# A change to a kernel

A Trainium2 kernel in Tile. Each change is traced through the code before it is run; then its result is given, and at the end why.

## The inputs

From the reference program:

~~~python
kernel_name = 'mk_conv_preact_d4_conv_nchw16_f64d04'
~~~

The reference program's inputs, by name, type and shape:

~~~text
x: float32 [16, 16, 256, 256]
L0_conv_weight: float32 [16, 16, 3, 3]
L1_conv_filter_w: float32 [16, 16, 5]
L2_conv_ty: float32 [1, 256]
L2_conv_tx: float32 [1, 256]
L2_conv_weights_pole1: complex64 [16, 16, 4]
L2_conv_weights_pole2: complex64 [16, 16, 4]
L2_conv_weights_residue: complex64 [16, 16, 4, 4]
L3_conv_weight_int8: float32 [16, 16, 3, 3]
L3_conv_scale_weight: float32 [16]
L3_conv_bias: float32 [16]
~~~

## The kernel

This version passes the check below. Parts that the changes do not touch are left out, as marked.

~~~python
from contextlib import ExitStack
import numpy as np
import concourse.bass as bass
import concourse.tile as tile
from concourse import bass_isa, mybir
from concourse._compat import with_exitstack
F32 = mybir.dt.float32
BF16 = mybir.dt.bfloat16
AF = mybir.ActivationFunctionType
ALU = mybir.AluOpType
AX = mybir.AxisListType
PSUM = bass.MemoryType.PSUM
DRAM = bass.MemoryType.DRAM
P = 128
C = 16
S = 8
R = 32
RC = 8
N = 256
NX = 129
NP = 4
KP = C * NP
ROUND = 12582912.0
TWO_PI = float(np.float32(2.0 * np.pi))
BELOW_TWO_PI = 6.283185
# ... lines 26 to 31 left out
    def cos(a, b):
        return np.cos(2.0 * np.pi * (np.outer(a, b) % N) / N)
    def sin(a, b):
        return np.sin(2.0 * np.pi * (np.outer(a, b) % N) / N)
# ... lines 36 to 81 left out
    at, where, cols = 0, {}, []
# ... lines 83 to 90 left out
CONST, ROWS, WHERE = constants()
def bc(ap, axis, count):
    ap = ap.unsqueeze(axis)
    shape = list(ap.shape)
    shape[axis] = count
    return ap.to_broadcast(shape)
@with_exitstack
def layers(ctx, tc, x, w0, w1, w3, sw, bias, ty, tx, p1a, p1b, p1c, p2a, p2b, p2c, resa, resb,
           const, rows, out):
    nc = tc.nc
    B = x.shape[0]
    BK = B * C
    BG = 4
    dram = ctx.enter_context(tc.tile_pool(name="dram", bufs=1, space=DRAM))
    x2d = [dram.tile([C, N, N], F32, tag=f"x2d{b}", name=f"x2d{b}") for b in range(B)]
    x3d = [dram.tile([C, N, N], F32, tag=f"x3d{b}", name=f"x3d{b}") for b in range(B)]
    alphad = dram.tile([N, 2, 2, 8, B // BG, NX, BG], F32, tag="alphad", name="alphad")
    mixd = dram.tile([N // 2, 4, C, 2, 2, B, 32], F32, tag="mixd", name="mixd")
    keep = ctx.enter_context(tc.tile_pool(name="keep", bufs=1))
    small = ctx.enter_context(tc.tile_pool(name="small", bufs=4))
    def table(pool, name):
        at, n = WHERE[name]
        t = pool.tile([P, n], F32, tag=f"c_{name}", name=f"c_{name}")
        nc.sync.dma_start(t, const[:, at : at + n])
        return t
    def tt(eng, o, a, b, op):
        eng.tensor_tensor(o, a, b, op)
    V, Q = nc.vector, nc.gpsimd
    MUL, ADD, SUB = ALU.mult, ALU.add, ALU.subtract
    strip = table(keep, "strip").rearrange("p (m s) -> p m s", s=S)
    bc2 = keep.tile([P, B, 8, 2], F32, tag="bc2", name="bc2")
    so = keep.tile([P, 1], F32, tag="so", name="so")
    bi = keep.tile([P, 1], F32, tag="bi", name="bi")
    nc.sync.dma_start(so, sw)
    nc.sync.dma_start(bi, bias)
    def rsqrt(pool, dst, var, shape):
        s = pool.tile(shape, F32, tag="rs_s", name="rs_s")
        r = pool.tile(shape, F32, tag="rs_r", name="rs_r")
        nc.scalar.activation(s, var, AF.Sqrt)
        V.reciprocal(r, s)
        tt(V, r, r, var, MUL)
        tt(V, r, r, s, ADD)
        V.tensor_scalar(r, r, 0.5, None, MUL)
        V.reciprocal(dst, r)
    def strip_weights(pool, src, taps, dtype, name, parts):
        raw = pool.tile([P, taps, C], F32, tag=f"{name}r", name=f"{name}r")
        nc.sync.dma_start(raw, src)
        n = sum(c for _, _, c, _ in parts)
        w = pool.tile([P, n, P], dtype, tag=name, name=name)
        for to, frm, count, m in parts:
            for i in range(count):
                tt(Q, w[:, to + i, :].rearrange("p (o s) -> p o s", s=S), bc(raw[:, frm + i, :], 2, S),
                   bc(strip[:, m, :], 1, C), MUL)
        return w
    def taps3x3(w, flip):
        taps = []
        for dy in (0, -1, 1):
            for dx in (0, -1, 1):
                ky, kx = (1 - dy, 1 - dx) if flip else (1 + dy, 1 + dx)
                far = None if dy == 0 else w[:, (9 if dy < 0 else 12) + kx, :]
                taps.append((dy, dx, w[:, 3 * ky + kx, :], far))
        return taps
    def conv(psum, v, taps, done):
        for t in range(R // 2):
            ps = psum.tile([P, 2, N], F32, tag="ps_c", name="ps_c")
# ... lines 156 to 168 left out
    def by_strip(d):
        return d.rearrange("c (s r) w -> (c s) r w", s=S)
    SL = 32
    CH = 4
    SC = SL // CH
    W1 = 264
    U = N + 3
    def by_slot(d, r, s0, n):
        return d.rearrange("c (y s r) w -> (c y) s r w", y=2, r=4)[:, s0 : s0 + n, r, :]
    quads = [slice(32 * r, 32 * r + 32) for r in range(4)]
    halves = [slice(0, 64), slice(64, 128)]
    with ExitStack() as es:
        wp = es.enter_context(tc.tile_pool(name="a_w", bufs=1))
        xp = es.enter_context(tc.tile_pool(name="a_x", bufs=2 * CH))
        op = es.enter_context(tc.tile_pool(name="a_o", bufs=3))
        sp = es.enter_context(tc.tile_pool(name="a_s", bufs=2))
        cp = es.enter_context(tc.tile_pool(name="a_c", bufs=4))
        ps_0 = es.enter_context(tc.tile_pool(name="a_ps_0", bufs=3, space=PSUM))
        ps_1 = es.enter_context(tc.tile_pool(name="a_ps_1", bufs=2, space=PSUM))
        ps_s = es.enter_context(tc.tile_pool(name="a_ps_s", bufs=1, space=PSUM))
        group, first, ones = table(wp, "group4"), table(wp, "first"), table(wp, "ones")
        wt0 = wp.tile([P, 12, 64], F32, tag="wt0", name="wt0")
        nc.sync.dma_start(wt0, w0)
        wt1 = wp.tile([P, 6 * 64], F32, tag="wt1", name="wt1")
        nc.sync.dma_start(wt1, w1)
        va, vb = (wp.tile([P, SL, N + 2], F32, tag=k, name=k) for k in ("va", "vb"))
        v1 = wp.tile([P, (SL + 1) * W1 + 8], F32, tag="v1", name="v1")
# ... lines 196 to 198 left out
        def cell(n, name):
            return cp.tile([P, n], F32, tag=name, name=name)
        class Chain:
            def __init__(self):
                self.mv = cell(6, "mv")
                self.m3 = self.mv.rearrange("p (k m) -> p k m", m=2)
                Q.memset(self.mv, 0.0)
            def take(self, k, st, pads=None):
                mv = self.m3[:, k, :]
                V.bn_aggr(mv, st.rearrange("p a b -> p (a b)"))
                if pads is not None:
                    f = U / N
                    d, e = cell(1, "pd"), cell(1, "pe")
                    Q.tensor_scalar(d, mv[:, 0:1], pads, None, SUB)
                    tt(Q, e, d, d, MUL)
                    Q.tensor_scalar(mv[:, 0:1], d, f, pads, MUL, ADD)
                    Q.tensor_scalar(e, e, 1.0 - f, mv[:, 1:2], MUL, ADD)
                    Q.tensor_scalar(mv[:, 1:2], e, f, None, MUL)
            def means(self):
                ps = ps_s.tile([P, 16], F32, tag="ps_gn", name="ps_gn")
                nc.tensor.matmul(ps[:, 0:6], lhsT=group, rhs=self.mv, start=True, stop=True)
                gm = self.gm = cell(6, "gm")
                V.tensor_copy(gm, ps[:, 0:6])
                self.g3 = gm.rearrange("p (k m) -> p k m", m=2)
                self.d, self.nm = cell(3, "gd"), cell(3, "nm")
                tt(Q, self.d, self.m3[:, :, 0], self.g3[:, :, 0], SUB)
                tt(Q, self.d, self.d, self.d, MUL)
                Q.tensor_scalar(self.nm, self.g3[:, :, 0], -1.0, None, MUL)
            def spreads(self):
                ps = ps_s.tile([P, 16], F32, tag="ps_gn", name="ps_gn2")
                nc.tensor.matmul(ps[:, 0:3], lhsT=group, rhs=self.d, start=True, stop=True)
                self.var, self.s = cell(3, "gv"), cell(3, "sq")
                V.scalar_tensor_tensor(self.var, ps[:, 0:3], 1e-5, self.g3[:, :, 1], ADD, ADD)
                nc.scalar.activation(self.s, self.var, AF.Sqrt)
            def roots(self):
                r, self.rs, self.bias = cell(3, "rr"), cell(3, "rs"), cell(1, "bi")
                V.reciprocal(r, self.s)
                tt(V, r, r, self.var, MUL)
                tt(V, r, r, self.s, ADD)
                V.tensor_scalar(r, r, 0.5, None, MUL)
                V.reciprocal(self.rs, r)
                tt(V, self.bias, self.nm[:, 0:1], self.rs[:, 0:1], MUL)
            def select(self):
                rn = cell(2, "rn")
                Q.tensor_copy(rn[:, 0:1], self.rs[:, 2:3])
                Q.tensor_scalar(rn[:, 1:2], self.nm[:, 2:3], 2.0, None, MUL)
                self.sel = cp.tile([P, 8, 2], F32, tag="sel", name="sel")
                tt(Q, self.sel, bc(rn, 1, 8), bc(first, 2, 2), MUL)
            def to_all(self, b):
                ps = ps_s.tile([P, 16], F32, tag="ps_gn", name="ps_b")
                nc.tensor.matmul(ps, lhsT=ones, rhs=self.sel.rearrange("p a b -> p (a b)"), start=True, stop=True)
                V.tensor_copy(bc2[:, b, :, :].rearrange("p a b -> p (a b)"), ps)
        class Sample:
            pass
        def new_sample(b):
            o = Sample()
            o.b, o.xt, o.outs = b, [None] * CH, []
            o.st0, o.st1 = (sp.tile([P, SL // 2, 6], F32, tag=k, name=f"{k}_{b}") for k in ("st0", "st1"))
            return o
        def load(o, c):
            o.xt[c] = xp.tile([P, SC, N], F32, tag="xt", name=f"xt{o.b}_{c}")
            for r in range(4):
                nc.sync.dma_start(o.xt[c][quads[r]], by_slot(x[o.b], r, SC * c, SC))
        def see(o, c, part):
            for t in range(2 * part, 2 * part + 2):
                V.bn_stats(o.st0[:, SC // 2 * c + t, :], o.xt[c][:, 2 * t : 2 * t + 2, :].rearrange("p a b -> p (a b)"))
        def windows(o, g, c):
            def act(rows_, slots, src):
                scale, bias = g.rs[rows_, 0:1], g.bias[rows_]
                nc.scalar.activation(va[rows_, slots, 1 : 1 + N], src, AF.Identity, bias=bias, scale=scale)
                for to, frm in ((0, N - 1), (1 + N, 0)):
                    Q.tensor_scalar(va[rows_, slots, to : to + 1], src[:, :, frm : frm + 1], scale, bias, MUL, ADD)
# ... lines 271 to 275 left out
            yield
            n = SC if c + 1 < CH else SC - 1
            act(q3, slice(s0 + 1, s0 + 1 + n), o.xt[c][q3, 0:n, :])
            yield
            nc.sync.dma_start(vb[32:96, s0 : s0 + SC, :], va[32:96, s0 : s0 + SC, :])
            lo = max(s0, 1)
            for q_ in (quads[0], q3):
                nc.sync.dma_start(vb[q_, lo - 1 : s0 + SC - 1, :], va[q_, lo : s0 + SC, :])
                if c == 0:
                    nc.sync.dma_start(vb[q_, SL - 1 : SL, :], va[q_, 0:1, :])
            yield
        def layer0(o, t):
            ps = ps_0.tile([P, 2, N], F32, tag="ps_0", name="ps_0")
            for j in range(3):
                for h, (v, edge) in enumerate(((va, 0), (vb, SL - 1))):
# ... lines 291 to 293 left out
                    for k, (lo, hi, w) in enumerate(work):
                        nc.tensor.matmul(ps[halves[h], lo:hi, :], lhsT=wt0[:, w, :],
                                         rhs=v[:, 2 * t + lo : 2 * t + hi, j : j + N],
                                         start=j == 0 and k == 0, stop=j == 2 and hi == 2)
            k = 2 * t % SC
            xr = o.xt[2 * t // SC][:, k : k + 2, :]
            tt(V, xr, xr, ps, ADD)
            V.bn_stats(o.st1[:, t, :], xr.rearrange("p a b -> p (a b)"))
        def scaled(o, g):
            o.g = g
            o.w1 = sp.tile([P, 6 * 64], F32, tag="w1s", name="w1s")
            Q.tensor_scalar(o.w1, wt1, g.rs[:, 1:2], None, MUL)
            tt(Q, o.w1[:, 0:P], o.w1[:, 0:P], eye, ADD)
        def skewed(o, c, r, on_v=False):
            q_ = quads[r]
            to = v1s[q_, SC * c : SC * c + SC, 7 - r : 7 - r + N]
            if on_v:
                V.tensor_scalar(to, o.xt[c][q_], o.g.nm[q_, 1:2], None, ADD)
            else:
                nc.scalar.activation(to, o.xt[c][q_], AF.Identity, bias=o.g.nm[q_, 1:2])
            if c + 1 == CH and r == 3:
                Q.tensor_copy(v1s[0:64, SL, :], v1s[0:64, 0, :])
        def layer1(o, t):
            ps = ps_1.tile([P, 2, 512], F32, tag="ps_1", name="ps_1")
            for k in range(2):
                s = 2 * t + k
                before, after = (s - 1, 128) if s else (SL - 1, 192), (s + 1, 256 if s + 1 < SL else 320)
                for first_, pair in ((True, ((s, 4, 0), (s, 4, 64))),
                                     (False, ((before[0], 0, before[1]), (after[0], 8, after[1])))):
                    for h, (at, shift, w) in enumerate(pair):
                        lo = at * W1 + shift
                        nc.tensor.matmul(ps[halves[h], k, 0:U], lhsT=o.w1[:, w : w + 64], rhs=v1[:, lo : lo + U],
                                         start=first_, stop=not first_)
            k = 2 * t % SC
            if k == 0:
                o.outs.append(op.tile([P, SC, U], F32, tag="x2s", name="x2s"))
            to, mu = o.outs[-1][:, k : k + 2, :], o.g.g3[:, 1, 0:1]
            if t < T // 2 - 1:
                nc.scalar.activation(to, ps[:, :, 0:U], AF.Identity, bias=mu)
            else:
                V.tensor_scalar(to, ps[:, :, 0:U], mu, None, ADD)
        def leave(o, c):
            for r in range(4):
                q_ = quads[r]
                for lo, n in ((0, 3 - r), (U - r, r)):
                    if n:
                        Q.tensor_copy(o.outs[c][q_, :, lo : lo + n], bc(bc(o.g.g3[q_, 1, 0], 1, SC), 2, n))
            for r in range(4):
                Q.dma_start(by_slot(x2d[o.b], r, SC * c, SC), o.outs[c][quads[r], :, 3 - r : 3 - r + N])
            if c == 0:
                o.st2 = sp.tile([P, SL, 6], F32, tag="st2", name=f"st2_{o.b}")
        def leave_stats(o, slots):
            for s_ in slots:
                if s_ < SL:
                    V.bn_stats(o.st2[:, s_, :], o.outs[s_ // SC][:, s_ % SC, :])
        es.enter_context(tc.manual_schedule(engines={
            mybir.EngineType.PE, mybir.EngineType.DVE, mybir.EngineType.Activation, mybir.EngineType.Pool}))
        T = SL // 2
        LAG = 5
        def half0(b):
            past = samples[b - 1] if b else None
            older = samples[b - 2] if b > 1 else None
            nxt = new_sample(b + 1) if b + 1 < B else None
            samples.append(nxt)
            for t in range(T):
                layer0(samples[b], t)
                if past:
                    for k in range(4 * t // 3, min(4 * (t + 1) // 3, 16)):
                        skewed(past, k // 4, k % 4)
                if older and t < LAG:
                    leave_stats(older, range(2 * (T - LAG + t), 2 * (T - LAG + t) + 2))
                if nxt:
                    if t in (4, 7, 10, 13):
                        load(nxt, (t - 4) // 3)
                    if t > 7 and (t - 8) % 3 < 2:
                        see(nxt, (t - 8) // 3, (t - 8) % 3)
        def half1(b):
            o = samples[b] if b < B else None
            past = samples[b - 1] if b else None
            nxt = samples[b + 1] if b + 1 < B else None
            older = samples[b - 2] if b > 1 else None
            g = Chain()
            w = (step for c in range(CH) for step in windows(nxt, g, c)) if nxt else iter(())
            for t in range(T):
                if past:
# ... lines 379 to 383 left out
                if t == 0:
                    if o:
                        g.take(1, o.st1)
                    if older:
                        g.take(2, older.st2, older.g.g3[:, 1, 0:1])
                if nxt and 1 <= t < 3:
                    see(nxt, CH - 1, t - 1)
                if nxt and t == 3:
                    g.take(0, nxt.st0)
                if t == 4:
# ... lines 394 to 396 left out
                if t == 6:
                    g.roots()
                if t == 13 and o:
                    scaled(o, g)
                if t > 6:
                    next(w, None)
                    next(w, None)
                if older and t == 10:
                    g.select()
                if older and t == 12:
                    g.to_all(b - 2)
        samples = [new_sample(0)]
# ... lines 409 to 418 left out
        for c in range(CH):
            for _ in windows(samples[0], g, c):
                pass
        for b in range(B):
            half0(b)
# ... lines 424 to 437 left out
    late = ctx.enter_context(tc.tile_pool(name="late", bufs=1))
    gall = late.tile([P, B, P], F32, tag="gall", name="gall")
    def over_step(pool, t, name):
        d = pool.tile([P, 2], F32, tag=f"d_{name}", name=f"d_{name}")
        nc.sync.dma_start(d, t[:, 0:2].to_broadcast([P, 2]))
        r = pool.tile([P, 1], F32, tag=f"r_{name}", name=f"r_{name}")
        tt(V, r, d[:, 1:2], d[:, 0:1], SUB)
        V.tensor_scalar(r, r, float(N), None, MUL)
        V.reciprocal(r, r)
        return r
    FC = 8
    HC = 2
    new = lambda pool, shape, name: pool.tile([P, *shape], F32, tag=name, name=name)
    between = ExitStack()
    late2 = between.enter_context(tc.tile_pool(name="late2", bufs=1))
    t2 = new(late2, [HC, C, NX, 2], "t2")
    wy = new(late2, [N], "wy")
    pyr, pyi, py2 = (new(late2, [HC, C], k) for k in ("pyr", "pyi", "py2"))
    mod, alone, imag, real = (table(late2, k) for k in ("mod", "alone", "imag", "real"))
    blocks = [slice(k * P // 4, (k + 1) * P // 4) for k in range(4)]
    def sums_over_q(pool, psum):
        turn, turn_q = table(pool, "turn"), table(pool, "turn_q")
        vi = table(pool, "vi").rearrange("p (v i) -> p v i", v=2)
        wx = new(pool, [NX], "wx")
        for w, t, lo, n in ((wy, ty, 0, N), (wx, tx, 2 * N, NX)):
            rs = over_step(pool, t, f"c{lo}")
            for v in range(2):
                nc.sync.dma_start(w[64 * v : 64 * v + 64],
                                  rows[:, lo + v * n : lo + (v + 1) * n].to_broadcast([64, n]))
            V.tensor_scalar(w, w, rs, TWO_PI, MUL, MUL)
        pxr, pxi, px2 = (new(pool, [HC, C], k) for k in ("pxr", "pxi", "px2"))
        cf = new(pool, [HC * C, 4, NP], "cf")
        for k, at in enumerate(blocks):
            nc.sync.dma_start(pyr[at], p1c[0])
# ... lines 472 to 474 left out
        for v in range(2):
            nc.sync.dma_start(cf[64 * v : 64 * v + 64].rearrange("p n m q -> p (n m q)"), resb)
        yield
        for t, k in ((pyi, 0), (pxi, 0)):
            V.tensor_scalar(t, t, turn[:, k : k + 1], None, MUL)
# ... lines 480 to 482 left out
        V.tensor_scalar(pxr, pxr, turn[:, 3:4], None, MUL)
        tt(Q, cf, cf, bc(bc(turn_q, 1, HC * C), 3, NP), MUL)
        yield
        KQ = 4
        for h in range(HC):
            for k0 in range(0, C, KQ):
                e, g = new(pool, [KQ, NX], "qe"), new(pool, [KQ, NX], "qg")
                of = lambda c: bc(c[:, h, k0 : k0 + KQ], 2, NX)
                tt(Q, e, bc(wx, 1, KQ), of(pxi), SUB)
                nc.scalar.activation(g, e, AF.Square)
                tt(Q, g, g, of(px2), ADD)
                yield
                V.reciprocal(g, g)
                yield
                V.scalar_tensor_tensor(e, e, turn[:, 2:3], of(pxr), MUL, ADD)
                tt(V, e, e, g, MUL)
                w = new(pool, [2 * KQ, 2, 8, 8], "qw")
                c0 = h * C + k0
                for v in range(2):
                    tt(Q, w[:, :, v], bc(cf[:, c0 : c0 + KQ].rearrange("p n (m r) q -> p (n m) (r q)", m=2), 3, 8),
                       bc(bc(vi[:, v], 1, 8), 1, 2 * KQ), MUL)
                yield
                for k in range(KQ):
                    ps = psum.tile([P, 512], F32, tag="ps_a", name="ps_t")
                    for m in range(2):
                        nc.tensor.matmul(ps[:, m * NX : (m + 1) * NX], start=m == 0, stop=m == 1, rhs=e[:, k],
                                         lhsT=w[:, 2 * k + m].rearrange("p v r i -> p (v r i)"), skip_group_check=True)
                    nc.scalar.copy(t2[:, h, k0 + k].rearrange("p x r -> p r x"),
                                   ps[:, 0 : 2 * NX].rearrange("p (r x) -> p r x", r=2))
                    if k % 2:
                        yield
        a = new(pool, [HC, C], "qa")
        Q.tensor_copy(a, t2[:, :, :, 0, 0])
        Q.tensor_scalar(t2[:, :, :, 0, 0], t2[:, :, :, 0, 1], -1.0, None, MUL)
        Q.tensor_copy(t2[:, :, :, 0, 1], a)
        yield
    with ExitStack() as es:
        wp = es.enter_context(tc.tile_pool(name="b_w", bufs=1))
        ps_y = es.enter_context(tc.tile_pool(name="b_ps_y", bufs=3, space=PSUM))
        ps_a = es.enter_context(tc.tile_pool(name="b_ps_a", bufs=3, space=PSUM))
        ps_d = es.enter_context(tc.tile_pool(name="b_ps_d", bufs=2, space=PSUM))
# ... lines 524 to 526 left out
        hats = [wp.tile([P, 2, C, 2, KP], F32, tag=f"hat{m}", name=f"hat{m}") for m in range(2)]
        rt = wp.tile([P, C, 2, KP], F32, tag="rt", name="rt")
        xp = es.enter_context(tc.tile_pool(name="b_x", bufs=4))
        up = es.enter_context(tc.tile_pool(name="b_u", bufs=3))
        yp = es.enter_context(tc.tile_pool(name="b_y", bufs=3))
        ap_ = es.enter_context(tc.tile_pool(name="b_a", bufs=3))
        with ExitStack() as tmp:
            tp = tmp.enter_context(tc.tile_pool(name="b_t", bufs=1))
            full = table(tp, "full").rearrange("p (h m f) -> p h m f", m=2, h=2)
            nat, diag = table(tp, "nat"), table(tp, "diag")
            for m, (t, pole) in enumerate(((ty, p1b), (tx, p2b))):
                rs = over_step(tp, t, f"b{m}")
                w = tp.tile([P, 2], F32, tag=f"wn{m}", name=f"wn{m}")
                V.tensor_scalar(w, nat, rs, TWO_PI, MUL, MUL)
                pr, pi, h = (tp.tile([P, C * KP], F32, tag=k, name=f"{k}{m}") for k in ("pr", "pi", "h"))
                nc.sync.dma_start(pr, pole[0:1, :].to_broadcast([P, C * KP]))
                nc.sync.dma_start(pi, pole[1:2, :].to_broadcast([P, C * KP]))
                re, im, nre = (tp.tile([P, 2, C * KP], F32, tag=k, name=f"{k}{m}") for k in
                               ("re", "im", "nre"))
                nw = tp.tile([P, 2], F32, tag=f"nw{m}", name=f"nw{m}")
                V.tensor_scalar(nw, w, -1.0, None, MUL)
                tt(Q, h, pr, pr, MUL)
                for o in range(2):
                    e, g = (tp.tile([P, C * KP], F32, tag=f"{k}{o}", name=f"{k}{m}{o}") for k in ("e", "g"))
# ... lines 551 to 557 left out
                for o in range(2):
                    for i in range(0, C, 8):
                        cols = slice(i * KP, (i + 8) * KP)
                        for r, parts_ in enumerate(((re, im), (im, nre))):
                            ps = ps_y.tile([P, 8, KP], F32, tag="ps_y", name="ps_hat")
                            for k, v_ in enumerate(parts_):
                                nc.tensor.matmul(ps.rearrange("p i k -> p (i k)"), lhsT=full[:, o, k],
                                                 rhs=v_[:, o, cols], start=k == 0, stop=k == 1)
                            nc.scalar.copy(hats[m][:, o, i : i + 8, r, :], ps)
            res = tp.tile([P, 2, C, NP], F32, tag="res", name="res")
            for r in range(2):
                for h in range(2):
                    nc.sync.dma_start(res[h * KP : (h + 1) * KP, r], resa[r])
            for r in range(2):
                tt(V, rt[:, :, r, :].rearrange("p i (k q) -> p i k q", q=NP), bc(res[:, r], 2, C),
                   bc(bc(diag, 1, C), 3, NP), MUL)
        lp = es.enter_context(tc.tile_pool(name="b_l", bufs=2))
        cp = es.enter_context(tc.tile_pool(name="b_c", bufs=2 * BG))
        gp = es.enter_context(tc.tile_pool(name="b_g", bufs=2))
        qp = es.enter_context(tc.tile_pool(name="b_q", bufs=1))
        rows2 = alphad.rearrange("(p s) h r i q x b -> p s h r i q (x b)", s=2)
        es.enter_context(tc.manual_schedule(engines={mybir.EngineType.PE}))
        def quarters(b, g):
            xt = xp.tile([P, 2, 2, N], F32, tag="xt", name="xt")
            nc.sync.dma_start(xt, x2d[b].rearrange("c (h p) w -> p c h w", p=P)[:, 2 * g : 2 * g + 2])
            u = up.tile([P, 2, 2, N], F32, tag="u", name="u")
            V.scalar_tensor_tensor(u[:, 0], xt[:, :, 0, :], bc2[:, b, g, 1:2], xt[:, :, 1, :], ADD, ADD)
            tt(Q, u[:, 1], xt[:, :, 0, :], xt[:, :, 1, :], SUB)
            qd = up.tile([P, 2, 2, 2, P], F32, tag="qd", name="qd")
            for c, op_ in enumerate((ADD, SUB)):
                tt(V, qd[:, c], u[:, :, :, 0:P], u[:, :, :, P:N], op_)
            return qd
        def forth(b, i, v):
            y = yp.tile([P, 2, 3 * P], F32, tag="y", name="y")
            for c in range(2):
                ps = ps_y.tile([P, 512], F32, tag="ps_y", name="ps_y")
                to = ps[:, 0 : 2 * P].rearrange("p (r a f) -> p r a f", r=2, a=2)
                for a in range(2):
                    nc.tensor.matmul(to[:, :, a, :], lhsT=v[:, c, a, i % 2, :], start=a == 0, stop=a == 1,
                                     rhs=y1[:, a].rearrange("p (r f) -> p r f", r=2))
                for a in range(2):
                    nc.tensor.matmul(ps[:, 2 * P : 3 * P], lhsT=v[:, c, a, i % 2, :], start=False, stop=a == 1,
                                     rhs=hats[0][:, a, i].rearrange("p r k -> p (r k)"), skip_group_check=True)
                nc.scalar.activation(y[:, c, :], ps[:, 0 : 3 * P], AF.Copy, scale=bc2[:, b, i // 2, 0:1])
            return y
        def across(b, i, y, al, acc):
            sums = []
            for part, f in ((0, x1), (1, x2)):
                ps = ps_a.tile([P, 512], F32, tag="ps_a", name="ps_a")
                for c, (lo, hi) in enumerate(((0, 65), (65, NX))):
                    nc.tensor.matmul(ps[:, 0 : 2 * NX].rearrange("p (r x) -> p r x", r=2)[:, :, lo:hi],
                                     lhsT=y[:, c, part * P : (part + 1) * P], start=c == 0, stop=c == 1,
                                     rhs=f[:, 2 * lo : 2 * hi].rearrange("p (r x) -> p r x", r=2))
                sums.append(ps[:, 0 : 2 * NX])
            pc = ap_.tile([P, 2 * NX], F32, tag="pc", name="pc")
            nc.scalar.copy(pc, sums[0])
            flat = lambda t: t.rearrange("p r x -> p (r x)")
            V.scalar_tensor_tensor(flat(al[:, 0, :, :, b % BG]), sums[1], not0, pc, MUL, ADD)
# ... lines 616 to 620 left out
            ps = ps_d.tile([P, P], F32, tag="ps_d", name="ps_d")
            for c in range(2):
                nc.tensor.matmul(ps, lhsT=y[:, c, 2 * P :], start=c == 0, stop=c == 1,
                                 rhs=hats[1][:, c, i].rearrange("p r k -> p (r k)"))
            to = acc if i == 0 else gp.tile([P, 2, 2, KP], F32, tag="prod", name="prod")
            tt(V, to, bc(ps.rearrange("p (r k) -> p r k", r=2), 1, 2), bc(rt[:, i], 2, 2), MUL)
            if i:
                tt(Q, acc, acc, to, ADD)
        def project(b, acc):
            pt = gp.tile([P, 2, KP], F32, tag="pt", name="pt")
            qt = gp.tile([P, 2, KP], F32, tag="qt", name="qt")
            tt(V, pt[:, 0, :], acc[:, 0, 0, :], acc[:, 1, 1, :], SUB)
            tt(V, pt[:, 1, :], acc[:, 0, 1, :], acc[:, 1, 0, :], ADD)
            V.tensor_scalar(qt[:, 0, :], pt[:, 1, :], -1.0, None, MUL)
            V.tensor_copy(qt[:, 1, :], pt[:, 0, :])
            ps = ps_d.tile([P, P], F32, tag="ps_d", name="ps_g")
            for w, t in ((m1, pt), (m2, qt)):
                nc.tensor.matmul(ps, lhsT=w, rhs=t.rearrange("p r k -> p (r k)"), start=w is m1, stop=w is m2)
            V.tensor_copy(gall[:, b, :], ps)
        before, accs, due = None, [], []
        aside = sums_over_q(qp, ps_a)
        order = [(b0 + b, i) for b0 in range(0, B, BG) for i in range(0, C, 2) for b in range(BG)]
        for n, (b, i0) in enumerate(order):
            v = quarters(b, i0 // 2)
            if b % BG == 0:
                als = [lp.tile([P, 2, 2, NX, BG], F32, tag=f"al{k}", name=f"al{k}") for k in range(2)]
            if i0 == 0:
                accs.append(cp.tile([P, 2, 2, KP], F32, tag="acc", name="acc"))
            for k in range(2):
                y = forth(b, i0 + k, v)
                if due:
                    project(*due.pop())
                if before:
                    across(*before)
                    if before[1] == C - 1:
                        due.append((before[0], before[-1]))
                before = (b, i0 + k, y, als[k], accs[b])
            if n > 7 and n % 2:
                next(aside, None)
        across(*before)
        project(B - 1, before[-1])
        for _ in aside:
            pass
    with ExitStack() as es:
        ps_s = es.enter_context(tc.tile_pool(name="c_ps_s", bufs=2, space=PSUM))
        ps_m = es.enter_context(tc.tile_pool(name="c_ps_m", bufs=4, space=PSUM))
        zp = es.enter_context(tc.tile_pool(name="c_z", bufs=1))
        fp = es.enter_context(tc.tile_pool(name="c_f", bufs=2))
        lp = es.enter_context(tc.tile_pool(name="c_l", bufs=2))
        sp = es.enter_context(tc.tile_pool(name="c_s", bufs=2))
        gp = es.enter_context(tc.tile_pool(name="c_g", bufs=3))
        op = es.enter_context(tc.tile_pool(name="c_o", bufs=3))
        NF = N // 4
        FB = 4 * B // BG
        def poles(e8):
            af = afs[e8] = new(fp, [HC, 2, C, FC], "af")
            e, g = new(fp, [HC, C, FC], "ae"), new(fp, [HC, C, FC], "ag")
            for h in range(HC):
                tt(V, e[:, h], bc(wy[:, FC * e8 : FC * e8 + FC], 1, C), bc(pyi[:, h], 2, FC), SUB)
            yield
            tt(V, g, e, e, MUL)
            yield
            tt(V, g, g, bc(py2, 3, FC), ADD)
            yield
            V.reciprocal(g, g)
            yield
            for k, at in enumerate(blocks):
                tt(V, af[at, :, 1 - k % 2], e[at], g[at], MUL)
                yield
                tt(V, af[at, :, k % 2], g[at], bc(pyr, 3, FC)[at], MUL)
                yield
        KC = 8
        afs, lss, sks = {}, {}, {}
        def masked(n, k0):
            if n == NF:
                return
            ls = []
            for h in range(HC):
                l = new(lp, [KC, 4, 2, 8], f"l{h}")
                for r in range(2):
                    a = afs[n // 2][:, h, r, k0 : k0 + KC, n % 2 * 4 : n % 2 * 4 + 4]
                    tt(Q, l[:, :, :, r], bc(a, 3, 8), bc(bc(mod, 1, 4), 1, KC), MUL)
                ls.append(l.rearrange("p k f r i -> p k (f r i)"))
            lss[n, k0] = ls
        def system(n):
            sk = sks[n] = new(sp, [NX, 2 * C], "sk")
            for k0 in range(0, C, KC):
                masked(*((n, KC) if k0 == 0 else (n + 1, 0)))
                ls = lss.pop((n, k0))
                for k in range(k0, k0 + KC, 2):
                    ps = ps_s.tile([P, 2, 512], F32, tag="ps_s", name="ps_s")
                    for d in range(2):
                        for h in range(HC):
                            nc.tensor.matmul(ps[64 * h : 64 * h + 64, d, 0 : 2 * NX], lhsT=ls[h][:, k + d - k0],
                                             rhs=t2[:, h, k + d].rearrange("p x r -> p (x r)"), start=True, stop=True)
                        if d:
                            copy = V.tensor_copy if n == 0 and k % 4 else nc.scalar.copy
                            copy(sk[:, :, 2 * k : 2 * k + 4].rearrange("p x (k r) -> p x k r", r=2),
                                 ps[:, :, 0 : 2 * NX].rearrange("p k (x r) -> p x k r", r=2))
                        yield
        PX = 32
        GX = 8
        def load(n, h, f, to):
            rows_ = slice(64 * h + 16 * f, 64 * h + 16 * f + 16)
            nc.sync.dma_start(zs[n % 2][rows_, 4 * to : 4 * to + 4].rearrange("p q x b -> p (q x b)"),
                              alphad[4 * n + f, h].rearrange("r i q x b -> (r i) (q x b)"))
        def leave(n, p_):
            nc.sync.dma_start(mixd[2 * n + p_].rearrange("t k r u b g -> (t k r) (u b g)"),
                              obs[n][:, p_].rearrange("p u b g -> p (u b g)"))
        es.enter_context(tc.manual_schedule(engines={
            mybir.EngineType.PE, mybir.EngineType.DVE, mybir.EngineType.Activation, mybir.EngineType.Pool}))
        zs = [new(zp, [FB, NX, BG], f"z{k}") for k in range(2)]
        V.memset(zs[0], 0.0)
        Q.memset(zs[1], 0.0)
        for h in range(HC):
            for f in range(4):
                for to in ((0, 1) if f < 2 else (f,)):
                    load(0, h, f, to)
        for e8 in range(2):
            for _ in poles(e8):
                pass
        masked(0, 0)
        for to in range(2):
            block = zs[0][:, 4 * to : 4 * to + 4]
            V.tensor_scalar(block, block, alone[:, to : to + 1], None, MUL)
        for _ in system(0):
            pass
        def moves(n, at):
            if n and at in (2, 5):
                leave(n - 1, at // 3)
            if n == 1 and at == 0:
                Q.memset(zs[0][:, 0:8], 0.0)
            if n + 1 < NF and at % 3 == 1 and at < 24:
                part = at // 3
                h, f = part % 2, part // 2
                V.memset(zs[(n + 1) % 2][64 * h : 64 * h + 64, 4 * f, 0, 0:1], 0.0)
                load(n + 1, h, f, f)
        obs = {}
        coming = iter(())
        for n in range(NF):
            z, sk = zs[n % 2], sks.pop(n)
            steps = system(n + 1) if n + 1 < NF else iter(())
            ob = obs[n] = new(op, [2, 2, B, PX], "ob")
            def product(to, x_):
                nc.tensor.matmul(to, lhsT=sk[:, x_], rhs=z[:, :, x_], start=True, stop=True)
            for at in range(PX):
                if at % GX == 0:
                    ps = ps_m.tile([P, GX, 4 * B], F32, tag="ps_m", name="ps_m")
                if at == PX // 2 and n % 2 == 0 and n // 2 + 2 < NF // 2:
                    coming = poles(n // 2 + 2)
                moves(n, at)
                for a in range(4):
                    product(ps[32 * a : 32 * a + 32, at % GX], 1 + PX * a + at)
                if at % GX == GX - 1:
                    v = ps.rearrange("p g (n s b) -> p g n s b", n=2, s=2)
                    other = gp.tile([P, GX, 2, B], F32, tag="other", name="other")
                    nc.scalar.copy(other, v[:, :, :, 1])
                    for u, op_ in enumerate((ADD, SUB)):
                        tt(V, ob[:, :, u, :, at - GX + 1 : at + 1].rearrange("p n b g -> p g n b"), v[:, :, :, 0], other, op_)
                if at == GX:
                    first = slice(0, 32)
                    pe = ps_m.tile([P, GX, 4 * B], F32, tag="ps_m", name="ps_e")
                    product(pe[first, 0], 0)
                    alone_ = gp.tile([P, 2, 2, B], F32, tag="alone_", name="alone_")
                    V.tensor_copy(alone_[first], pe[first, 0].rearrange("p (n s b) -> p n s b", n=2, s=2))
                    for u, (op_, new_, old) in enumerate(((ADD, imag, real), (SUB, real, imag))):
                        e = gp.tile([P, 2, B], F32, tag=f"e{u}", name=f"e{u}")
                        to = ob[first, :, u, :, 0]
                        tt(Q, e[first], alone_[first, :, 0], alone_[first, :, 1], op_)
                        Q.tensor_scalar(e[first], e[first], new_[first], None, MUL)
                        Q.tensor_scalar(to, to, old[first], None, MUL)
                        tt(Q, to, to, e[first], ADD)
                if at % 2:
                    next(steps, None)
                if at % 4 == 2:
                    next(coming, None)
            for _ in steps:
                pass
        for p_ in range(2):
            leave(NF - 1, p_)
    between.close()
    last_ = ctx.enter_context(tc.tile_pool(name="last", bufs=1))
    mv3 = last_.tile([P, BK, 2], F32, tag="mv3", name="mv3")
    mx3 = last_.tile([P, BK], F32, tag="mx3", name="mx3")
    mn3 = last_.tile([P, BK], F32, tag="mn3", name="mn3")
    a3 = last_.tile([P, B], F32, tag="a3", name="a3")
    b3 = last_.tile([P, B], F32, tag="b3", name="b3")
    with ExitStack() as es:
        wp = es.enter_context(tc.tile_pool(name="d_w", bufs=1))
        ps_f = es.enter_context(tc.tile_pool(name="d_ps_f", bufs=2, space=PSUM))
        ps_z = es.enter_context(tc.tile_pool(name="d_ps_z", bufs=3, space=PSUM))
        ps_o = es.enter_context(tc.tile_pool(name="d_ps_o", bufs=3, space=PSUM))
# ... lines 813 to 815 left out
        exps = [wp.tile([P, C, 2, P], F32, tag=f"exp{m}", name=f"exp{m}") for m in range(2)]
        op = es.enter_context(tc.tile_pool(name="d_o", bufs=3))
        with ExitStack() as tmp:
            tp = tmp.enter_context(tc.tile_pool(name="d_t", bufs=1))
            quarter, sign = table(tp, "quarter"), table(tp, "sign")
            for m, (t, pole) in enumerate(((ty, p1a), (tx, p2a))):
                tb = tp.tile([P, N], F32, tag="tb", name=f"tb{m}")
                nc.sync.dma_start(tb, t[:, :].to_broadcast([P, N]))
                pr, pi = (tp.tile([P, C], F32, tag=k, name=f"{k}{m}") for k in ("dpr", "dpi"))
# ... lines 825 to 829 left out
                a, u = (tp.tile([P, C, N], F32, tag=k, name=f"{k}{m}") for k in ("da", "du"))
                ex = tp.tile([P, C, N], F32, tag="dex", name=f"dex{m}")
                tt(V, a, bc(tb, 1, C), bc(pr, 2, N), MUL)
                nc.scalar.activation(ex, a, AF.Exp)
                tt(V, u, bc(tb, 1, C), bc(pi, 2, N), MUL)
                V.tensor_scalar(u, u, quarter, None, ADD)
                V.tensor_scalar(a, u, ROUND, ROUND, ADD, SUB)
# ... lines 837 to 843 left out
        fp = es.enter_context(tc.tile_pool(name="d_f", bufs=3))
        tp = es.enter_context(tc.tile_pool(name="d_zt", bufs=5))
        zp = es.enter_context(tc.tile_pool(name="d_z", bufs=3))
        xp = es.enter_context(tc.tile_pool(name="d_x", bufs=4))
        BD = 8
        cells = [(a, c) for a in range(2) for c in range(2)]
        def along_y(b, k, ot):
            ps = ps_z.tile([P, 2, 2, P], F32, tag="ps_z", name="ps_z")
            for a, c in cells:
                for t in range(4):
                    r, half = t // 2, t % 2
                    nc.tensor.matmul(ps[32 * t : 32 * t + 32, a, c, :], lhsT=ot[:, a, k % 2, 2 * c + half, r, b % BD],
                                     rhs=inv[:, a, r], start=True, stop=True)
            zt = tp.tile([P, 2, 2, P], F32, tag="zt", name="zt")
            nc.scalar.copy(zt, ps)
            return zt
        def along_x(b, k, zt, fs, xt):
            ps = ps_o.tile([P, 2, 2, P], F32, tag="ps_o", name="ps_o")
            for a, c in cells:
                nc.tensor.matmul(ps[:, a, c, :], lhsT=zt[:, a, c, :], rhs=last[:, c, :], start=True, stop=False)
                nc.tensor.matmul(ps[:, a, c, :], lhsT=fs[:, k % 2, a, :], rhs=exps[1][:, k, c, :], start=False, stop=True)
            rq = zp.tile([P, 2, 2, P], F32, tag="rq", name="rq")
            nc.scalar.copy(rq, ps)
            w = zp.tile([P, 2, 2, P], F32, tag="w", name="w")
            for h, op_ in enumerate((ADD, SUB)):
                tt(Q, w[:, h], rq[:, 0], rq[:, 1], op_)
            o = zp.tile([P, 2, 2, P], F32, tag="o", name="o")
# ... lines 871 to 876 left out
            st = small.tile([P, 6], F32, tag="st3", name="st3")
# ... lines 878 to 882 left out
        with tc.manual_schedule(engines={mybir.EngineType.PE}):
            before = []
            for k, b in [(k, b) for k in range(0, C, 2) for b in range(B)]:
                if b % BD == 0:
                    ot = op.tile([P, 2, 2, 4, 2, BD, 32], F32, tag="ot", name="ot")
# ... lines 888 to 895 left out
                xt = xp.tile([P, 2, 2, N], F32, tag="xt3", name="xt3")
                nc.sync.dma_start(xt, x2d[b][k : k + 2].rearrange("c (h p) w -> p c h w", p=P))
                fs = fp.tile([P, 2, 2, P], F32, tag="fs", name="fs")
                ps = ps_f.tile([P, 512], F32, tag="ps_f", name="ps_f")
                nc.tensor.matmul(ps, lhsT=gall[:, b, :], start=True, stop=True,
                                 rhs=exps[0][:, k : k + 2].rearrange("p k a y -> p (k a y)"))
                nc.scalar.copy(fs.rearrange("p k a y -> p (k a y)"), ps)
                now = [(b, k_, along_y(b, k_, ot), fs, xt) for k_ in (k, k + 1)]
                for args in before:
# ... lines 905 to 908 left out
        tp = es.enter_context(tc.tile_pool(name="d_e", bufs=1))
        G2 = BK // 2
        new = lambda shape, name: tp.tile(shape, F32, tag=name, name=name)
        ps = ps_f.tile([P, 512], F32, tag="ps_f", name="ps_avg")
        nc.tensor.matmul(ps[:, 0 : 2 * BK], lhsT=mean, rhs=mv3.rearrange("p n m -> p (n m)"),
                         start=True, stop=True)
        avg = new([P, G2, 2, 2], "avg")
        V.tensor_copy(avg.rearrange("p g c m -> p (g c m)"), ps[:, 0 : 2 * BK])
        gm, gv, d = new([P, G2], "gm3"), new([P, G2], "gv3"), new([P, G2, 2], "d3")
        tt(V, gm, avg[:, :, 0, 0], avg[:, :, 1, 0], ADD)
        V.tensor_scalar(gm, gm, 0.5, None, MUL)
        pair = lambda t: t.rearrange("p (g c) -> p g c", c=2)
        tt(V, d, mv3.rearrange("p (g c) m -> p g c m", c=2)[:, :, :, 0], bc(gm, 2, 2), SUB)
        tt(V, d, d, d, MUL)
        ps = ps_f.tile([P, 512], F32, tag="ps_f", name="ps_var")
        nc.tensor.matmul(ps[:, 0:BK], lhsT=mean, rhs=d.rearrange("p g c -> p (g c)"), start=True, stop=True)
        tt(V, d, avg[:, :, :, 1], pair(ps[:, 0:BK]), ADD)
        tt(V, gv, d[:, :, 0], d[:, :, 1], ADD)
        V.tensor_scalar(gv, gv, 0.5, 1e-5, MUL, ADD)
        rstd = new([P, G2], "rstd3")
        rsqrt(tp, rstd, gv, [P, G2])
        far = new([P, G2, 2], "far3")
        tt(V, far, pair(mx3), bc(gm, 2, 2), SUB)
        tt(V, d, bc(gm, 2, 2), pair(mn3), SUB)
        tt(V, far, far, d, ALU.max)
        tt(V, far, far, bc(rstd, 2, 2), MUL)
        top, top_all, inv_scale = new([P, 1], "top"), new([P, 1], "top_all"), new([P, 1], "inv_scale")
        V.tensor_reduce(top, far.rearrange("p g c -> p (g c)"), AX.X, ALU.max)
        Q.partition_all_reduce(top_all, top, P, bass_isa.ReduceOp.max)
        V.tensor_scalar(top_all, top_all, 1.0 / 128.0, None, MUL)
        V.reciprocal(inv_scale, top_all)
        tt(V, so, so, top_all, MUL)
        sc, sh = new([P, B, 8], "sc3"), new([P, B, 8], "sh3")
        by_b = lambda t: t.rearrange("p (b g) -> p b g", b=B)
        V.tensor_scalar(sc, by_b(rstd), inv_scale, None, MUL)
        tt(V, sh, sc, by_b(gm), MUL)
        V.tensor_scalar(sh, sh, -1.0, None, MUL)
        pick = new([P, B, 8, 2], "pick3")
        for src, to in ((sc, a3), (sh, b3)):
            tt(V, pick, bc(src, 3, 2), bc(chan.rearrange("p (g c) -> p g c", c=2), 1, B), MUL)
            V.tensor_reduce(to, pick, AX.XY, ADD)
    with ExitStack() as es:
        wp = es.enter_context(tc.tile_pool(name="e_w", bufs=1))
        xp = es.enter_context(tc.tile_pool(name="e_x", bufs=3))
        up = es.enter_context(tc.tile_pool(name="e_u", bufs=3))
        rp = es.enter_context(tc.tile_pool(name="e_r", bufs=4))
        ps_c = es.enter_context(tc.tile_pool(name="e_ps", bufs=6, space=PSUM))
        wt = strip_weights(wp, w3, 9, BF16, "wt3", [(0, 0, 9, 0), (9, 0, 3, 3), (12, 6, 3, 4)])
        taps = taps3x3(wt, False)
        qs = [wp.tile([P, R, 260], BF16, tag=f"q{k}", name=f"q{k}") for k in range(2)]
# ... lines 959 to 961 left out
        for b in range(B):
            xt = xp.tile([P, R, N], F32, tag="xt4", name=f"xt4_{b}")
            q = qs[b % 2]
            for r in range(0, R, RC):
                rr = slice(r, r + RC)
                nc.sync.dma_start(xt[:, rr, :], by_strip(x3d[b])[:, rr, :])
                u = up.tile([P, RC, N], F32, tag="u", name="u")
# ... lines 969 to 971 left out
            def done(t, ps):
                o = rp.tile([P, 2, N], F32, tag="o", name="o")
                nc.scalar.activation(o, ps, AF.Identity, bias=bi, scale=so)
                xr = xt[:, 2 * t : 2 * t + 2, :]
                tt(V, xr, xr, o, ADD)
                if (2 * t + 2) % RC == 0:
                    rr = slice(2 * t + 2 - RC, 2 * t + 2)
                    Q.dma_start(by_strip(out[b])[:, rr, :], xt[:, rr, :])
            conv(ps_c, q, taps, done)
def laid_out(inputs):
    def parts(a, *axes):
        v = np.ascontiguousarray(a).view(np.float32).reshape(*a.shape, 2)
        return v.transpose(v.ndim - 1, *axes)
    def per_strip(a):
        return np.repeat(np.ascontiguousarray(a).reshape(C, -1), S, axis=0)
    def halves(a):
        a = a.reshape(*a.shape[:2], 2, 8, *a.shape[3:]).swapaxes(2, 3)
        return a.reshape(2, -1, *a.shape[3:])
    def placed(outs, taps):
        w = np.zeros((4, C, 2, len(outs), C, 2), np.float32)
        for row, q, to, tap, pairs in taps:
            for y, z in pairs:
                w[q, :, y, outs.index(to), :, z] = tap
        return w.reshape(P, -1)
    def by_q(a):
        part = lambda o, m: np.stack([a[r if o == m else 1 - r] for r in range(2)], 3)
        a = np.stack([np.stack([part(o, m) for m in range(2)], 3) for o in range(2)])
        return a.reshape(2 * a.shape[1], -1)
    own, other = ((0, 0), (1, 1)), ((0, 1), (1, 0))
    w0, cols = inputs["L0_conv_weight"].transpose(1, 2, 3, 0), []
    for outs, start, edge in (((0, 1), -1, -1), ((2, 3), 1, 4)):
        for at_edge in (own, other):
            for dx in (-1, 0, 1):
                cols.append(placed(outs, [(r, r % 4, to, w0[:, 1 + to - r, 1 - dx], at_edge if r == edge else own)
                                          for r in range(start, start + 4) for to in outs if abs(r - to) < 2]))
    conv0 = np.stack(cols, 1)
# ... lines 1008 to 1038 left out
def kernel(**inputs):
    import concourse.bacc as bacc
    from concourse.bass_utils import run_bass_kernel_spmd
    nc = bacc.Bacc("TRN2", target_bir_lowering=False, num_devices=1)
    given = laid_out({k: np.asarray(v) for k, v in inputs.items()})
    arrays = {f"in_{k}_dram": v for k, v in given.items()}
    args = [nc.dram_tensor(k, v.shape, F32, kind="ExternalInput").ap() for k, v in arrays.items()]
    out = nc.dram_tensor("out_0_dram", given["x"].shape, F32, kind="ExternalOutput").ap()
    with tile.TileContext(nc) as tc:
        layers(tc, *args, out)
    r = run_bass_kernel_spmd(nc, [arrays], core_ids=[0])
    return r.results[0]["out_0_dram"]
~~~

## The check

Each version is built for the chip and then run in the instruction-level simulator with its race detector on. The run must end, and the outputs must be finite and agree with the reference within bounds. A version can fail by a data race, a semaphore race, a deadlock, NaN or inf, wrong values, a read of memory that it has not written, or a refusal by the build. The simulator fills memory that was never written with NaN and refuses most reads of bytes that still belong to an earlier tile. Tile gives a tile its slot at its first write; tiles of one tag take their slots in the order in which the code first writes them, while other ready work may be reordered; a deadlock over slots is found when the kernel is built. The race detector takes semaphore waits and drains, with what follows from them, as order. Queue order serves between TensorE's matmuls and transposes, except in the row-tile case below; on another engine it does not order a compute instruction's write after an earlier compute instruction's read, whatever the distance. It also counts as data races, when nothing orders them, two engines on one PSUM bank and 32-partition quadrant, reads included; two matmuls from different row tiles of one tiling mode into one bank and quadrant; and two Pool instructions in which different Q7 cores both read or both write the same 16 partitions, the cores being counted from each operand's start partition. A wait on an engine's compute instruction covers its earlier compute instructions. Most reads of SBUF or PSUM bytes last written under another tensor's name are refused, padding included.

## Change 1, to the kernel above

~~~diff
--- before.py
+++ after.py
@@ -667,7 +667,7 @@
         zp = es.enter_context(tc.tile_pool(name="c_z", bufs=1))
         fp = es.enter_context(tc.tile_pool(name="c_f", bufs=2))
         lp = es.enter_context(tc.tile_pool(name="c_l", bufs=2))
-        sp = es.enter_context(tc.tile_pool(name="c_s", bufs=2))
+        sp = es.enter_context(tc.tile_pool(name="c_s", bufs=4))
         gp = es.enter_context(tc.tile_pool(name="c_g", bufs=3))
         op = es.enter_context(tc.tile_pool(name="c_o", bufs=3))
         NF = N // 4
@@ -689,35 +689,39 @@
                 yield
                 tt(V, af[at, :, k % 2], g[at], bc(pyr, 3, FC)[at], MUL)
                 yield
-        KC = 8
+        KC = 4
+        NE = N // FC
         afs, lss, sks = {}, {}, {}
-        def masked(n, k0):
-            if n == NF:
+        def masked(e8, k0):
+            if e8 == NE:
                 return
             ls = []
             for h in range(HC):
-                l = new(lp, [KC, 4, 2, 8], f"l{h}")
+                l = new(lp, [KC, FC, 2, 8], f"l{h}")
                 for r in range(2):
-                    a = afs[n // 2][:, h, r, k0 : k0 + KC, n % 2 * 4 : n % 2 * 4 + 4]
-                    tt(Q, l[:, :, :, r], bc(a, 3, 8), bc(bc(mod, 1, 4), 1, KC), MUL)
+                    a = afs[e8][:, h, r, k0 : k0 + KC]
+                    tt(Q, l[:, :, :, r], bc(a, 3, 8), bc(bc(mod, 1, FC), 1, KC), MUL)
                 ls.append(l.rearrange("p k f r i -> p k (f r i)"))
-            lss[n, k0] = ls
-        def system(n):
-            sk = sks[n] = new(sp, [NX, 2 * C], "sk")
+            lss[e8, k0] = ls
+        def system(e8):
+            for n in range(2):
+                sks[2 * e8 + n] = new(sp, [NX, 2 * C], "sk")
             for k0 in range(0, C, KC):
-                masked(*((n, KC) if k0 == 0 else (n + 1, 0)))
-                ls = lss.pop((n, k0))
+                masked(*((e8, k0 + KC) if k0 + KC < C else (e8 + 1, 0)))
+                ls = lss.pop((e8, k0))
                 for k in range(k0, k0 + KC, 2):
-                    ps = ps_s.tile([P, 2, 512], F32, tag="ps_s", name="ps_s")
-                    for d in range(2):
-                        for h in range(HC):
-                            nc.tensor.matmul(ps[64 * h : 64 * h + 64, d, 0 : 2 * NX], lhsT=ls[h][:, k + d - k0],
+                    for h in range(HC):
+                        ps = ps_s.tile([P, 2, 512], F32, tag="ps_s", name="ps_s")
+                        for d in range(2):
+                            nc.tensor.matmul(ps[:, d, 0 : 2 * NX], lhsT=ls[h][:, k + d - k0],
                                              rhs=t2[:, h, k + d].rearrange("p x r -> p (x r)"), start=True, stop=True)
-                        if d:
-                            copy = V.tensor_copy if n == 0 and k % 4 else nc.scalar.copy
-                            copy(sk[:, :, 2 * k : 2 * k + 4].rearrange("p x (k r) -> p x k r", r=2),
-                                 ps[:, :, 0 : 2 * NX].rearrange("p k (x r) -> p x k r", r=2))
-                        yield
+                            if d:
+                                for n in range(2):
+                                    copy = V.tensor_copy if e8 == 0 and n else nc.scalar.copy
+                                    copy(sks[2 * e8 + n][64 * h : 64 * h + 64, :, 2 * k : 2 * k + 4]
+                                         .rearrange("p x (k r) -> p x k r", r=2),
+                                         ps[64 * n : 64 * n + 64, :, 0 : 2 * NX].rearrange("p k (x r) -> p x k r", r=2))
+                            yield
         PX = 32
         GX = 8
         def load(n, h, f, to):
@@ -759,14 +763,16 @@
         coming = iter(())
         for n in range(NF):
             z, sk = zs[n % 2], sks.pop(n)
-            steps = system(n + 1) if n + 1 < NF else iter(())
+            if n % 2 == 0:
+                steps = system(n // 2 + 1) if n + 2 < NF else iter(())
+                next(steps, None)
             ob = obs[n] = new(op, [2, 2, B, PX], "ob")
             def product(to, x_):
                 nc.tensor.matmul(to, lhsT=sk[:, x_], rhs=z[:, :, x_], start=True, stop=True)
             for at in range(PX):
                 if at % GX == 0:
                     ps = ps_m.tile([P, GX, 4 * B], F32, tag="ps_m", name="ps_m")
-                if at == PX // 2 and n % 2 == 0 and n // 2 + 2 < NF // 2:
+                if at == 0 and n % 2 and n // 2 + 2 < NE:
                     coming = poles(n // 2 + 2)
                 moves(n, at)
                 for a in range(4):
@@ -794,8 +800,9 @@
                     next(steps, None)
                 if at % 4 == 2:
                     next(coming, None)
-            for _ in steps:
-                pass
+            if n % 2:
+                for _ in steps:
+                    pass
         for p_ in range(2):
             leave(NF - 1, p_)
     between.close()
~~~

### Trace

1. The diff, hunk by hunk.
- `c_s` goes from `bufs=2` to `bufs=4`: two more slots for tag `sk`.
- `KC` becomes 4 and `NE = N // FC` = 32 is added. `masked(e8, k0)` now makes `l0`, `l1` of `[4, 8, 2, 8]` from a whole `afs[e8]`.
- `system(e8)` makes two `sk` tiles. Its matmuls fill 128 PSUM partitions per `h`, and it copies each 64-partition half into `sks[2 * e8 + n]`.
- The main loop starts `system(n // 2 + 1)` at even n with one early `next`. It starts `poles(n // 2 + 2)` at odd n, `at == 0`.
- The drain of `steps` moves to odd n.

2. B has to be known for sizes. `load` writes `zs[n % 2][rows_, 4 * to : 4 * to + 4]` from a source whose q axis is `B // BG`. The two q extents match only at B // 4 = 4, so B = 16, and `FB = 4 * B // BG` = 16. This agrees with `to` reaching 3.

3. Question: does the larger `sk` pool fit? Bytes per partition while block c is open:
- `c_z`: 16·129·4·4 = 33024 each for `z0`, `z1`, so 66048.
- `c_f`: `af` 2·2·16·8·4 = 2048, `ae` 1024, `ag` 1024; times 2 = 8192.
- `c_l`: `l0`, `l1` are 4·8·2·8·4 = 2048 each, times 2 bufs = 8192. The old 8·4·2·8 shape is equal.
- `c_s`: 129·32·4 = 16512; times 2 was 33024, times 4 is 66048.
- `c_g`: `other` 1024, `alone_` 256, `e0` and `e1` 128 each; times 3 = 4608.
- `c_o`: 2·2·16·32·4 = 8192; times 3 = 24576.

The sum is 177664.

4. Pools opened earlier are still open. `late` holds `gall`, 16·128·4 = 8192. `late2` closes only at `between.close()`, after the block: `t2` 2·16·129·2·4 = 33024, `wy` 1024, and `pyr`, `pyi`, `py2` 128 each, so 34432 before its four tables. `keep` has `bc2` at 1024. The total is at least 177664 + 8192 + 34432 + 1024 = 221312 bytes, with `strip`, the tables and `small` uncounted.

5. The Trainium skill, on the SBUF page, gives 224 KiB active per partition on trn2 and about 208 KiB usable after the 16 KiB descriptor scratch. 208 KiB is 212992 bytes. The total exceeds it by at least 8320 bytes, outside the 5 KiB margin. Before the change it was at least 188288, with about 24 KB free; the growth is 33024.

6. Does the passing code already exceed 208 KiB elsewhere, which would disprove the limit? Block a: `va`+`vb` 66048, `v1` 34880, `xt` 8·8192 = 65536, `x2s` 3·8288 = 24864, `a_s` 2·3072 = 6144, `wt0` 3072, `wt1` 1536; total 202080. The small tables and cells add a few KB, still under 212992. Block d has `ot` 98304, `exps` 32768, `xt3` 16384, `d_z` 18432 or more, `zt` 10240, `fs` 6144, `gall` 8192 and `last` about 4 KB, near 195 KB plus small tiles. Neither disproves the limit, and no printed line returns the scratch to the pools.

7. PSUM: `ps_s` is two banks with 2 bufs, so 4, and `ps_m` is 8·64·4 = 2048 bytes with 4 bufs, so 4. Eight banks, unchanged. Each matmul writes 258 floats in one bank and is its own group. `ls` is `(k)(f r i)` with f = 8, so 128 columns; f 0..3 land on partitions 0..63, which is n = 0. The copy from `ps[64 * n ...]` to `sks[...][64 * h ...]` carries the right half. Both engines may read PSUM.

8. `sk` slots: system(0) takes 0 and 1, and system(1) takes 2 and 3 during n = 0, 1. system(2) at n = 2 reuses slots whose readers (products of n = 0, 1) precede it in code. No cycle there.

9. Question: are the poles ready when `masked` reads them? One `k0` gives 2 pairs × 2 h × 2 d = 8 yields. So `masked(e8 + 1, 0)` runs on the 25th `next` of `system(e8)`. For system(1): #1 is at the top of n = 0, #2 to #17 are n = 0's odd `at`, #18 is n = 1, at = 1, and #25 is n = 1, at = 15. That call reads `afs[2]`.

10. `poles(2)` starts at n = 1, at = 0, and advances at `at % 4 == 2`: 2, 6, 10, 14. Those four steps are the subtraction (with `af = afs[e8] = new(...)`), the square, the add of `py2` and the reciprocal. The first `tt(V, af[at, :, 1 - k % 2], ...)` comes on the fifth, at = 18. So at n = 1, at = 15, the Pool multiplies in `masked(2, 0)` name an `afs[2]` that nothing has written. There is no KeyError, since the tile exists, but no write precedes the read. The old order was sound: `poles(2)` started at n = 0, at = 16, and `masked(4, 0)` ran in system(3) during n = 2.

11. The same holds in a middle trip. At n = 31, `poles(17)` has four steps done when `masked(17, 0)` runs at at = 15. The last real case is n = 59 with `poles(31)`; at n = 61 `e8 == NE` returns. This is a second certain fault. It is either refused when the tile with no slot is read, or met as a read of unwritten or earlier-owned bytes.

12. The drain: 1 + 16 + 16 nexts cover 32 yields and the end, so `sks` is complete by the end of odd n. At n = 62 `steps` is empty, and `next(steps, None)` is harmless. That place closes.

13. Weighing: the space excess is independent of any schedule and is met in the build, before the simulator could see the unwritten `af`. The unwritten read is also certain and might itself be refused by the build. Without the space fault it would be a read of unwritten memory. The forecast is a build refusal for space in block c, with the early read of `afs[2]` behind it.

Verdict before the run: the build refuses it (chance of passing: 3 in 100).

### Result

The version was refused by the build.

~~~text
ValueError: Not enough space for pool "c_o" with 24 kb per partition, max_allocated=0 in MemoryType.SB. There was 15.25 kb per partition left
  Pool allocated at kernel.py:672
  line 1055, in kernel: layers(tc, *args, out)
~~~

## Trying a fix

Steps 3 to 5 found the space fault: `c_o` asks 24 kb, 15.25 kb remain, 8.75 kb short. All four `sk` slots are needed, so slots go from `c_o` and `c_g`. Steps 9 to 11 found the early `afs[2]` read; `poles` must start in even n.

~~~diff
--- before.py
+++ after.py
@@ -669,6 +669,6 @@
         lp = es.enter_context(tc.tile_pool(name="c_l", bufs=2))
         sp = es.enter_context(tc.tile_pool(name="c_s", bufs=4))
-        gp = es.enter_context(tc.tile_pool(name="c_g", bufs=3))
-        op = es.enter_context(tc.tile_pool(name="c_o", bufs=3))
+        gp = es.enter_context(tc.tile_pool(name="c_g", bufs=2))
+        op = es.enter_context(tc.tile_pool(name="c_o", bufs=2))
         NF = N // 4
         FB = 4 * B // BG
@@ -773,5 +773,5 @@
                 if at % GX == 0:
                     ps = ps_m.tile([P, GX, 4 * B], F32, tag="ps_m", name="ps_m")
-                if at == 0 and n % 2 and n // 2 + 2 < NE:
+                if at == 0 and n % 2 == 0 and n // 2 + 2 < NE:
                     coming = poles(n // 2 + 2)
                 moves(n, at)
~~~

`c_g` gives back 1.5 kb, so 16.75 kb remain for `c_o`'s 16 kb, a margin of only 0.75 kb. `ob` of n reuses n - 2, whose `leave` calls precede its first write. `poles(2)` takes its twelfth step at n = 1, at = 14, just before `masked(2, 0)` at 15. `afs[0]` has no later reader. The copies that shift partitions remain the untested part. Chance of passing: 86 in 100.

The patched version passed the check.

The run confirms that the pools now fit and that the check finds no fault in the early read's place or in the copies that shift partitions; the patched version was not run on a chip. The patch cures both faults for the check. It gives up the third slot of each `c_g` and `c_o` tag. The `poles` line was never run alone.

## Why change 1 failed

The rule is that a pool must fit in what the open pools leave per partition; the build's message applies it, and the Trainium skill's SBUF page gives about 208 KiB usable. Before the change, the two-slot `sk` ring kept the same `c_o` line within it.

The second rule is that, for most reads, a tile must be written before it is read. The old start of `poles` at even n, `at == 16`, protected the masks, which first read `afs[2]` during n = 2.

On a chip. The build refuses this version, so no program exists and nothing reaches a chip.

The trace in hindsight. The forecast was right, by the true cause. Steps 3 to 5 decided it: their lower bound lies 8320 bytes over 212992, and the build's shortfall is 8960. The result settles the doubt of step 6 whether a limit near 208 KiB binds; that step rested on blocks partly left out.

The second fault, of steps 9 to 11, was never run, because the build stopped first. The patched version removes it: `if at == 0 and n % 2 == 0` gives `poles(2)` eight steps in n = 0 and four more in n = 1 by at = 14.

To carry over. When a change raises the `bufs` of a pool with large tiles, add up every pool open at that point in bytes, outer pools included, against about 208 KiB per partition on trn2. When it also makes a consumer take larger blocks, count generator steps to see that the producer finishes first.
